# A change to a kernel

A Trainium2 kernel in Tile. Each change is traced through the code before it is run; then its result is given, and at the end why.

## The inputs

From the reference program:

~~~python
kernel_name = 'mk_gps_d2_gnn_r8_40cd40'
~~~

The reference program's inputs, by name, type and shape:

~~~text
x: float32 [1250, 512]
src: int32 [40000]
dst: int32 [40000]
edge_attr_8: float32 [40000, 8]
L0_gnn_Wq: float32 [512, 512]
L0_gnn_bq: float32 [512]
L0_gnn_Wk: float32 [512, 512]
L0_gnn_bk: float32 [512]
L0_gnn_Wv: float32 [512, 512]
L0_gnn_bv: float32 [512]
L0_gnn_Wo: float32 [512, 512]
L0_gnn_bo: float32 [512]
L0_gnn_ln_att_g: float32 [512]
L0_gnn_ln_att_b: float32 [512]
L0_gnn_ln_ff_g: float32 [512]
L0_gnn_ln_ff_b: float32 [512]
L0_gnn_W1: float32 [1024, 512]
L0_gnn_b1: float32 [1024]
L0_gnn_W2: float32 [512, 1024]
L0_gnn_b2: float32 [512]
L0_mix_Wq: float32 [512, 8, 64]
L0_mix_bq: float32 [8, 64]
L0_mix_Wk: float32 [512, 8, 64]
L0_mix_bk: float32 [8, 64]
L0_mix_Wv: float32 [512, 8, 64]
L0_mix_bv: float32 [8, 64]
L0_mix_Wo: float32 [8, 64, 512]
L0_mix_bo: float32 [512]
L0_mix_ln1_scale: float32 [512]
L0_mix_ln1_bias: float32 [512]
L0_mix_W1: float32 [512, 256]
L0_mix_b1: float32 [256]
L0_mix_W2: float32 [256, 512]
L0_mix_b2: float32 [512]
L0_mix_ln2_scale: float32 [512]
L0_mix_ln2_bias: float32 [512]
L0_ffn_ln_g: float32 [512]
L0_ffn_ln_b: float32 [512]
L0_ffn_Wq: float32 [512, 512]
L0_ffn_Wk: float32 [512, 512]
L0_ffn_Wv: float32 [512, 512]
L0_ffn_Wo: float32 [512, 512]
L0_ffn_qn_g: float32 [64]
L0_ffn_kn_g: float32 [64]
L0_ffn_gate_W: float32 [512, 8]
L0_ffn_gate_b: float32 [8]
L0_ffn_W1: float32 [8, 512, 256]
L0_ffn_b1: float32 [8, 256]
L0_ffn_W2: float32 [8, 256, 512]
L0_ffn_b2: float32 [8, 512]
L1_gnn_W_gcn: float32 [512, 512]
L1_gnn_b_gcn: float32 [512]
L1_gnn_W_dense: float32 [512, 512]
L1_gnn_b_dense: float32 [512]
L1_mix_w_qkv: float32 [1536, 512]
L1_mix_w_proj: float32 [512, 512]
L1_mix_b_proj: float32 [512]
L1_mix_w_q: float32 [8, 64]
L1_mix_w_k: float32 [8, 64]
L1_ffn_w_q: float32 [512, 512]
L1_ffn_keys: float32 [8, 256, 2, 32]
L1_ffn_weight_down_embed: float32 [8192, 512]
L1_ffn_weight_up_embed: float32 [8192, 512]
~~~

## The kernel

This version passes the check below. Parts that the changes do not touch are left out, as marked.

~~~python
import math
from contextlib import ExitStack
import numpy as np
import concourse.bass as bass
import concourse.tile as tile
from concourse import mybir
from concourse.masks import make_identity
from concourse._compat import with_exitstack
F32 = mybir.dt.float32
BF16 = mybir.dt.bfloat16
I32 = mybir.dt.int32
U32 = mybir.dt.uint32
AF = mybir.ActivationFunctionType
OP = mybir.AluOpType
AX = mybir.AxisListType
PSUM = bass.MemoryType.PSUM
DRAM = bass.MemoryType.DRAM
SYNC = mybir.DependencyInfo(mybir.DependencyClass.Sync, mybir.DependencyReason.DATA)
P = 128
N = 1250
NP = 1280
NT = NP // P
TAIL = N - (NT - 1) * P
C = 512
KC = C // P
H = 8
D = C // H
E = 40000
# ... lines 29 to 37 stand in the diff
WSHIFT = 40.0
CHUNKS = ((0, 512), (512, 512), (1024, 256))
GROUPS = ((0, 4), (4, 4), (8, 2))
NEXP = 8
TOPK = 16
NKEYS = 256
COLS = {}
for _name, _n in (
    ("mix_bq", 4), ("mix_b1", 2), ("att_g", 4), ("att_b", 4), ("gnn_bq", 4), ("gnn_bk", 4),
    ("ff_g", 4), ("ff_b", 4), ("gnn_b1", 8), ("hx_g", 4), ("hx_b", 4), ("qn_g", 1), ("kn_g", 1),
    ("moe_b1", 16), ("gcn_b", 4), ("l1_wq", 4), ("l1_wk", 4),
):
    COLS[_name] = (sum(n for _, n in COLS.values()), _n)
NCOL = sum(n for _, n in COLS.values())
MIX_ROWS = ("mix_bk", "mix_bv", "mix_bo", "ln1_s", "ln1_b", "mix_b2", "ln2_s", "ln2_b")
# ... lines 53 to 55 left out
def tile_gps_layers(ctx: ExitStack, tc: tile.TileContext, a, out):
    nc = tc.nc
    const = ctx.enter_context(tc.tile_pool(name="const", bufs=1))
    s_psum = ctx.enter_context(ExitStack())
    psum = s_psum.enter_context(tc.tile_pool(name="psum", bufs=1, space=PSUM))
    dram = ctx.enter_context(tc.tile_pool(name="dram", bufs=1, space=DRAM))
    def ps_mm(shape=(P, 512), name="mm"):
        return psum.tile(list(shape), F32, tag="mm", bufs=4, name=name)
    def ps_acc(shape=(P, 512), name="acc"):
        return psum.tile(list(shape), F32, tag="acc", bufs=2, name=name)
    def ps_tr(shape=(P, 512), name="tr"):
        return psum.tile(list(shape), F32, tag="tr", bufs=2, name=name)
    ident = const.tile([P, P], F32, name="ident")
    make_identity(nc, ident)
    ones = const.tile([P, P], F32, name="ones")
    nc.vector.memset(ones, 1.0)
# ... lines 72 to 100 stand in the diff
        nc.vector.tensor_scalar_add(w, v, eps)
        s = pool.tile(shape, F32, tag=tag + "s", name=name + "s")
        nc.scalar.activation(s, w, AF.Sqrt)
        r = pool.tile(shape, F32, tag=tag + "r", name=name + "r")
        nc.vector.reciprocal(r, s)
        nc.vector.tensor_mul(s, r, r)
        nc.vector.tensor_mul(s, s, w)
        nc.vector.tensor_scalar(s, s, -0.5, 1.5, op0=OP.mult, op1=OP.add)
        nc.vector.tensor_mul(r, r, s)
        return r
    def norm_stats(pool, x_t, eps, name):
        st = pool.tile([P, 6], F32, tag="ln_st", name=name + "st")
        nc.vector.bn_stats(st, x_t)
        mv = pool.tile([P, 2], F32, tag="ln_mv", name=name + "mv")
        nc.vector.bn_aggr(mv, st)
        return mv[:, 0:1], rsqrt(pool, mv[:, 1:2], [P, 1], eps, name)
    def norm(pool, dst, x_t, eps, name):
        m, r = norm_stats(pool, x_t, eps, name)
        nc.vector.tensor_scalar(dst, x_t, m, r, op0=OP.subtract, op1=OP.mult)
    def norm_affine(pool, dst, x_t, eps, g, b, name):
        m, r = norm_stats(pool, x_t, eps, name)
        nc.vector.scalar_tensor_tensor(dst, x_t, m, g, op0=OP.subtract, op1=OP.mult)
        nc.vector.scalar_tensor_tensor(dst, dst, r, b, op0=OP.mult, op1=OP.add)
    def transposed(dst, tiles, t, gain=None, shift=None):
        ps = ps_tr((P, KC, P))
        for c in range(KC):
            nc.tensor.transpose(ps[:, c, :], tiles[:, c * P:(c + 1) * P], ident)
        to = dst[:, :, t * P:(t + 1) * P]
        if gain is None:
            nc.any.tensor_copy(to, ps)
        else:
            for c in range(KC):
                nc.vector.tensor_scalar(to[:, c, :], ps[:, c, :], col(gain, c), col(shift, c),
                                        op0=OP.mult, op1=OP.add)
    def mm(ps, pairs):
        for i, (l, r) in enumerate(pairs):
            nc.tensor.matmul(ps, lhsT=l, rhs=r, start=i == 0, stop=i == len(pairs) - 1)
    def node_mm(ps, xT, t, w, n0=0, n1=C):
        mm(ps, [(xT[:, c, t * P:(t + 1) * P], w[:, c, n0:n1]) for c in range(xT.shape[1])])
# ... lines 140 to 145 stand in the diff
    xb_d = dram.tile([NP, C], F32, name="xb_d")
    x1_d = dram.tile([NP, C], F32, name="x1_d")
    s_xn = ctx.enter_context(ExitStack())
    pxn = s_xn.enter_context(tc.tile_pool(name="xn", bufs=1, side="right"))
    xn = pxn.tile([P, NT, C], F32, tag="xn", name="xn")
    s_edge = ctx.enter_context(ExitStack())
# ... lines 152 to 172 stand in the diff
    dst_i = edge_column("dst_i", a["dst"], 1, I32, 0)
    wgt = edge_column("wgt", a["edge_attr_8"], H, F32, -BIG)
    spare_i = pe.tile([P, G + 1], I32, name="spare_i")
    nc.gpsimd.iota(spare_i, pattern=[[P, G + 1]], base=NKEY, channel_multiplier=1)
    spare = pe.tile([P, G + 1], F32, name="spare")
    nc.vector.tensor_copy(spare, spare_i)
    key = pe.tile([P, EC], F32, name="key")
    srcf = pe.tile([P, EC], F32, name="srcf")
    nc.vector.tensor_copy(srcf, src_i)
    nc.vector.tensor_copy(key, dst_i)
    nc.vector.scalar_tensor_tensor(key, key, float(NP), srcf, op0=OP.mult, op1=OP.add)
    nc.vector.tensor_copy(key[EREM:, EF:EC], spare[EREM:, G:G + 1])
    keyrel = srcf
    nc.vector.tensor_tensor(keyrel[:, :EF].rearrange("p (s g) -> p s g", g=G),
# ... lines 187 to 192 stand in the diff
    nc.tensor.transpose(ps[:H, :], mx, ident)
    mxt = pe.tile([H, 1], F32, name="mxt")
    nc.vector.tensor_reduce(mxt, ps[:H, :], axis=AX.X, op=OP.max)
    ps = ps_tr((P, P))
    nc.tensor.matmul(ps[:, :H], lhsT=mxt[:, 0:1].to_broadcast([H, P]), rhs=ident[:H, :H],
                     start=True, stop=True)
# ... lines 199 to 246 stand in the diff
            prev, cur = (scattered[-1] if scattered else []), []
            for c in range(g):
                st = nc.gpsimd.indirect_dma_start(
                    out=adj, out_offset=bass.IndirectOffsetOnAxis(ap=idx[:, c:c + 1], axis=0),
                    in_=tot[:, c, :], in_offset=None, compute_op=OP.add)
                for x in cur:
                    tc.declare_no_dep(st.ins, x.ins, reason="rows of a group differ")
                for x in prev:
                    tc.add_manual_dep(st.ins, x.ins.name, SYNC, reason="rows of groups may agree")
                cur.append(st)
            scattered.append(cur)
            yield
    edges = scatter_edges()
    def pump(n):
# ... lines 261 to 276 stand in the diff
            else:
# ... lines 278 to 287 stand in the diff
        bke = row("mix_bk")
        nc.vector.tensor_scalar_add(bke, bke, eps)
        kp = pm.tile([P, NT, C], F32, tag="b", name="kp")
        va = pm.tile([P, NT, H, D + 1], F32, tag="c", name="va")
        nc.gpsimd.memset(va[:, :, :, D:D + 1], 1.0)
        for t in range(NT):
            ps = ps_mm()
            node_mm(ps, xnT, t, wk)
            nc.vector.tensor_tensor(kp[:, t, :], ps, bke, op=OP.add)
            nc.vector.tensor_scalar_max(kp[:, t, :], kp[:, t, :], eps)
            ps = ps_mm()
# ... lines 299 to 305 stand in the diff
                ps = ps_mm()
# ... lines 307 to 313 stand in the diff
            ps = ps_acc((P, 2, D + 1), name="kvps")
            for t in range(NT):
                n = TAIL if t == NT - 1 else P
                nc.tensor.matmul(ps, lhsT=kp[:n, t, j * P:(j + 1) * P], rhs=va[:n, t, 2 * j:2 * j + 2, :],
                                 start=t == 0, stop=t == NT - 1)
            nc.any.tensor_copy(kv[:D, j, 0, :], ps[:D, 0, :])
            nc.any.tensor_copy(kv[D:, j, 1, :], ps[D:, 1, :])
# ... lines 321 to 327 stand in the diff
        hT = pm.tile([P, KC, NP], F32, tag="a", name="hT")
        for t in range(NT):
            tc0 = slice(t * P, (t + 1) * P)
            at = pw.tile([P, H, D], F32, tag="at", name="at")
            rden = pw.tile([P, H], F32, tag="rden", name="rden")
            for i in range(2):
# ... lines 334 to 337 left out
                nc.vector.reciprocal(rden[:, 4 * i:4 * i + 4], ps[:, :, D])
                nc.vector.tensor_tensor(at[:, 4 * i:4 * i + 4, :], ps[:, :, :D],
                                        rden[:, 4 * i:4 * i + 4, None].to_broadcast([P, 4, D]), op=OP.mult)
            aT = pw.tile([P, KC, P], F32, tag="aT", name="aT")
            transposed(aT, at.rearrange("p h d -> p (h d)"), 0)
            ps = ps_mm()
            node_mm(ps, aT, 0, wo)
            nc.vector.tensor_tensor(h[:, t, :], ps, xn[:, t, :], op=OP.add)
# ... lines 346 to 359 stand in the diff
            node_mm(ps, hid, t, w2)
            f = pw.tile([P, C], F32, tag="f", name="f")
            nc.vector.tensor_tensor(f, ps, h[:, t, :], op=OP.add)
            nc.vector.tensor_tensor(f, f, row("mix_b2"), op=OP.add)
# ... lines 364 to 370 stand in the diff
            for j in range(4):
                nc.tensor.matmul(ps[D:D + 1, j, :], lhsT=mx[:, 4 * i + j:4 * i + j + 1], rhs=ident,
                                 start=True, stop=True)
            nc.scalar.activation(qt[D:D + 1, 4 * i:4 * i + 4, :], ps[D:D + 1], AF.Copy, scale=-1.0)
    def weighted_values(pool, qt, kT, va, groups, weigh, name):
        att = pool.tile([P, H, D], F32, tag="att", name=name)
        n_tiles = sum(n for _, n in groups)
        for i in range(2):
            acc = ps_acc((P, 4, D + 1), name="av")
            for j in range(4):
                hd = 4 * i + j
                done = 0
                for gi, (d0, dn) in enumerate(groups):
                    ps = ps_mm((P, 4, P), name="st")
                    for k in range(dn):
                        nc.tensor.matmul(ps[:, k, :], lhsT=kT[:, hd, (d0 + k) * P:(d0 + k + 1) * P],
                                         rhs=qt[:, hd, :], start=True, stop=True)
                    e = pool.tile([P, 4, P], F32, tag="e", name="e", bufs=3)
                    nc.scalar.activation(e[:, :dn], ps[:, :dn], AF.Exp, scale=0.125)
                    w = weigh(e, hd, gi, d0, dn)
                    for k in range(dn):
                        nc.tensor.matmul(acc[:, j, :], lhsT=w[:, k, :], rhs=va[:, d0 + k, hd, :],
                                         start=done == 0, stop=done == n_tiles - 1)
                        done += 1
            den = pool.tile([P, 4], F32, tag="den", name="den")
            nc.vector.tensor_copy(den, acc[:, :, D])
            nc.vector.scalar_tensor_tensor(den, den, 0.0, den, op0=OP.is_equal, op1=OP.add)
            rden = pool.tile([P, 4], F32, tag="rden", name="rden")
            nc.vector.reciprocal(rden, den)
            nc.vector.tensor_tensor(att[:, 4 * i:4 * i + 4, :], acc[:, :, :D],
                                    rden[:, :, None].to_broadcast([P, 4, D]), op=OP.mult)
        return att.rearrange("p h d -> p (h d)")
    def half(e):
        return slice(e * D, (e + 1) * D)
    s_gkv = ctx.enter_context(ExitStack())
    pg = s_gkv.enter_context(tc.tile_pool(name="gkv", bufs=1))
    kT = pg.tile([P, KC, NP], F32, name="kT")
    va = pg.tile([P, NT, C], F32, name="gva")
    with tc.tile_pool(name="gqkv", bufs=2) as pq:
        gbv = rows_bc(pq, a["gnn_rows"][0:2], 2, name="gbv")
        wk = load_w(pq, "gnn_WkT", KC, C, bufs=3)
        wq = load_w(pq, "gnn_WqT", KC, C, bufs=3)
        wv = load_w(pq, "gnn_WvT", KC, C, bufs=3)
# ... lines 414 to 421 left out
        for c0, cn in CHUNKS:
# ... lines 423 to 441 left out
    SW = 256
    adj_v = adj[0:NKEY, :].rearrange("(d s) c -> d (s c)", s=NP)
    with (tc.tile_pool(name="gatt", bufs=1) as pa, tc.tile_pool(name="gattw", bufs=2) as pw,
          tc.tile_pool(name="gpsum", bufs=1, space=PSUM) as psum):
        def ps_pair(name):
            return psum.tile([P, 2, 512], F32, tag="pair", bufs=2, name=name)
        def ps_one(shape=(P, 512), dt=F32, name="one"):
            return psum.tile(list(shape), dt, tag="one", bufs=1, name=name)
        wo = load_w(pa, "gnn_WoT", KC, C)
        svs = [pa.tile([P, KC, 2, D], BF16, name=f"gsv{i}") for i in range(2)]
        for sv in svs:
# ... lines 453 to 460 left out
        spread = pa.tile([P, KC, P], F32, name="gspread")
# ... lines 462 to 476 left out
        def find_max(s0, slabs):
            q = pw.tile([P, KC, SW], F32, tag="q", name="q")
            nc.scalar.dma_start(q, q_d[:, :, s0:s0 + SW])
            sh = pw.tile([P, KC, SW], BF16, tag="sh", name="sh")
            for i in range(SW // P):
                t = s0 // P + i
                mine = slice(i * P, (i + 1) * P)
                cnt = pa.tile([P, NP], F32, name="cnt")
                none = pw.tile([P, NP], BF16, tag="none", name="none")
                mxc = pw.tile([P, H, len(CHUNKS)], F32, tag="mxc", name="mxc")
                for g, (d0, dn) in enumerate(GROUPS):
                    ps = ps_one((P, 4, P), name="cntps")
                    for k in range(dn):
                        nc.tensor.transpose(ps[:, k, :], slabs[d0 + k][:, mine, H], ident)
                    to = slice(d0 * P, (d0 + dn) * P)
                    nc.scalar.copy(cnt[:, to], ps.rearrange("p d x -> p (d x)")[:, :dn * P])
                    nc.vector.tensor_scalar(none[:, to], cnt[:, to], 0.0, -BIG, op0=OP.is_equal, op1=OP.mult)
                    for m in range(KC):
                        st = ps_pair("sc")
                        for e in range(2):
                            nc.tensor.matmul(st[:, e, :dn * P], lhsT=q[half(e), m, mine],
                                             rhs=kT[half(e), m, to], start=True, stop=True)
                        for e in range(2):
                            junk = pw.tile([P, 512], BF16, tag="junk", name="junk")
                            nc.vector.tensor_tensor_reduce(
                                out=junk[:, :dn * P], in0=st[:, e, :dn * P], in1=none[:, to], scale=1.0,
                                scalar=LOWEST, op0=OP.add, op1=OP.max,
                                accum_out=mxc[:, 2 * m + e, g:g + 1])
                nc.scalar.dma_start(cnt_d[t * P:(t + 1) * P, :], cnt)
                mx = pw.tile([P, H], F32, tag="mx", name="mx")
                nc.vector.tensor_reduce(mx, mxc, axis=AX.X, op=OP.max)
                nc.vector.scalar_tensor_tensor(mx, mx, -0.1 * BIG, mx, op0=OP.is_gt, op1=OP.mult)
                sv = svs[i]
                hi = sv[:, :, :, 0]
                mv = mx.rearrange("p (m e) -> p m e", m=KC)
                nc.vector.tensor_scalar_mul(hi, mv, -1.0)
                nc.vector.scalar_tensor_tensor(sv[:, :, :, 1], mv, -1.0, hi, op0=OP.mult, op1=OP.subtract)
                pt = ps_one((P, KC, P), BF16, "shT")
                for m in range(KC):
                    nc.tensor.transpose(pt[:, m, :], sv[:, m].rearrange("p e d -> p (e d)"), identb)
                nc.scalar.copy(sh[:, :, mine], pt)
            return q, sh
        def attend(s0, slabs, q, sh):
            avs = [psum.tile([P, 2, SW], F32, tag="av", bufs=2, name="av") for _ in range(2)]
            dn = psum.tile([P, SW], F32, tag="dn", bufs=1, name="dn")
            for d in range(0, NT, 2):
                for g in range(2):
                    exs = []
                    for i in range(2):
                        m = 2 * g + i
                        st = ps_pair("st")
# ... lines 528 to 531 left out
                        for k in range(2):
                            for e in range(2):
                                nc.tensor.matmul(st[:, e, k * SW:(k + 1) * SW],
                                                 lhsT=kT[half(e), m, (d + k) * P:(d + k + 1) * P],
                                                 rhs=q[half(e), m, :], start=False, stop=k == 1,
                                                 skip_group_check=True)
                        ex = pw.tile([P, 2, SW, 2], F32, tag="ex", name="ex", bufs=3)
# ... lines 539 to 544 left out
                    for i in range(2):
                        for k in range(2):
                            for e in range(2):
                                hd = 2 * (2 * g + i) + e
                                nc.tensor.matmul(avs[g][half(e), i, :],
                                                 lhsT=va[:, d + k, hd * D:(hd + 1) * D], rhs=exs[i][:, k, :, e],
                                                 start=d + k == 0 and i == 0, stop=d + k == NT - 1,
                                                 skip_group_check=True)
# ... lines 553 to 559 left out
            rd = pw.tile([P, SW], F32, tag="rd", name="rd")
# ... lines 561 to 563 left out
            attT = pa.tile([P, KC, SW], F32, name="attT")
            for m in range(KC):
                bc = ps_one(name="bc")
                nc.tensor.matmul(bc[:, :SW], lhsT=spread[:, m, :], rhs=rd, start=True, stop=True)
                bs = pw.tile([P, SW], F32, tag="bs", name="bs")
# ... lines 569 to 580 left out
        for s0 in range(0, NP, SW):
# ... lines 582 to 586 left out
            if nxt:
                qsh = find_max(s0 + SW, slabs)
    s_gkv.close()
    psum = s_psum.enter_context(tc.tile_pool(name="psum2", bufs=1, space=PSUM))
    pxn = ctx.enter_context(tc.tile_pool(name="xn2", bufs=1))
    X = ctx.enter_context(tc.tile_pool(name="X", bufs=1)).tile([P, NT, C], F32, name="X")
    with tc.tile_pool(name="gff", bufs=1) as pf, tc.tile_pool(name="gffw", bufs=2) as pw:
        w1 = load_w(pf, "gnn_W1T", KC, 1024, tag="w1")
        w2 = load_w(pf, "gnn_W2T", 8, C, tag="w2")
        zT = pf.tile([P, KC, NP], F32, name="zT2")
        for t in range(NT):
            nc.sync.dma_start(X[:, t, :], x1_d[t * P:(t + 1) * P, :])
            z = pw.tile([P, C], F32, tag="z", name="z")
            norm(pw, z, X[:, t, :], 1e-5, "lnf")
            transposed(zT, z, t, "ff_g", "ff_b")
        for c0, cn in CHUNKS:
            hT = pw.tile([P, 8, 512], F32, tag="hT", name="hT")
            for m in range(8):
                ps = ps_mm()
                chan_mm(ps[:, :cn], w1, m, zT, c0, cn)
                nc.scalar.activation(hT[:, m, :cn], ps[:, :cn], AF.Silu, bias=col("gnn_b1", m))
            for t in range(c0 // P, (c0 + cn) // P):
                xm = pw.tile([P, C], F32, tag="xm", name="xm", bufs=3)
                nc.scalar.dma_start(xm, xm_d[t * P:(t + 1) * P, :])
                ps = ps_mm()
                node_mm(ps, hT, t - c0 // P, w2)
                nc.vector.tensor_tensor(X[:, t, :], ps, X[:, t, :], op=OP.add)
# ... lines 614 to 633 stand in the diff
                ss = pw.tile([P, H], F32, tag="ss", name="ss")
                nc.vector.tensor_reduce(ss, sq.rearrange("p (h d) -> p h d", h=H), axis=AX.X, op=OP.add)
                r = rsqrt(pw, ss, [P, H], 1e-12, name, tag="l2")
# ... lines 637 to 692 stand in the diff
            eb2 = pf.tile([NEXP, C], F32, name="eb2")
            nc.sync.dma_start(eb2, a["L0_ffn_b2"])
            gate = pf.tile([P, NT, NEXP], F32, name="gate")
            for t in range(NT):
                ps = ps_tr((P, NEXP))
                node_mm(ps, yT, t, gw, 0, NEXP)
                nc.vector.tensor_tensor(gate[:, t, :], ps, gb[:, 0, :], op=OP.add)
            gr = pf.tile([P, NT], F32, name="gr")
            nc.vector.tensor_reduce(gr, gate, axis=AX.X, op=OP.max)
            nc.vector.tensor_tensor(gate, gate, gr[:, :, None].to_broadcast([P, NT, NEXP]), op=OP.subtract)
            nc.scalar.activation(gate, gate, AF.Exp)
            nc.vector.tensor_reduce(gr, gate, axis=AX.X, op=OP.add)
            nc.vector.reciprocal(gr, gr)
            nc.vector.tensor_tensor(gate, gate, gr[:, :, None].to_broadcast([P, NT, NEXP]), op=OP.mult)
            for t in range(NT):
                ps = ps_tr((P, P))
                nc.tensor.transpose(ps[:NEXP, :], gate[:, t, :], ident)
                gT = pw.tile([NEXP, P], F32, tag="gT", name="gT")
                nc.any.tensor_copy(gT, ps[:NEXP, :])
                ps = ps_mm()
                nc.tensor.matmul(ps, lhsT=gT, rhs=eb2, start=True, stop=True)
                nc.vector.tensor_tensor(X[:, t, :], X[:, t, :], ps, op=OP.add)
            for e in range(NEXP):
                w1 = pw.tile([P, KC, 256], F32, tag="w1", name="w1", bufs=3)
                nc.sync.dma_start(w1, a["L0_ffn_W1"][e].rearrange("(c p) o -> p c o", p=P))
                w2 = pw.tile([P, 2, C], F32, tag="w2", name="w2", bufs=3)
# ... lines 719 to 731 left out
    with tc.tile_pool(name="l1", bufs=1) as pl, tc.tile_pool(name="l1w", bufs=2) as pw:
# ... lines 733 to 738 left out
        xs = pxn.tile([P, NT, C], F32, tag="xn", name="xs")
# ... lines 740 to 748 left out
        ps = ps_mm()
# ... lines 750 to 821 left out
        cn = NP // 5
        for c0 in range(0, NP, cn):
# ... lines 824 to 828 left out
        ps = ps_tr((P, NT))
# ... lines 830 to 835 left out
        for c0, cn in CHUNKS:
# ... lines 837 to 847 left out
    with tc.tile_pool(name="peer", bufs=1) as pl, tc.tile_pool(name="peerw", bufs=2) as pw:
        wq = load_w(pl, "L1_ffn_w_q", KC, C, tag="wq")
# ... lines 850 to 861 left out
            qT = pw.tile([P, KC, P], F32, tag="qT", name="qT")
# ... lines 863 to 879 left out
            sc = pw.tile([P, H, TOPK, TOPK], F32, tag="sc", name="sc")
# ... lines 881 to 893 left out
                ex = pw.tile([P, NKEYS], F32, tag="ex", name="ex")
# ... lines 895 to 924 left out
    def half(x):
        y = np.zeros((P, 1), np.float32)
        y[:D, 0] = x
        return y
    cols = {
        "mix_bq": chan(i["L0_mix_bq"]), "mix_b1": chan(i["L0_mix_b1"]),
        "att_g": chan(i["L0_gnn_ln_att_g"]), "att_b": chan(i["L0_gnn_ln_att_b"]),
        "gnn_bq": chan(i["L0_gnn_bq"]), "gnn_bk": chan(i["L0_gnn_bk"]),
        "ff_g": chan(i["L0_gnn_ln_ff_g"]), "ff_b": chan(i["L0_gnn_ln_ff_b"]),
        "gnn_b1": chan(i["L0_gnn_b1"]), "hx_g": chan(i["L0_ffn_ln_g"]), "hx_b": chan(i["L0_ffn_ln_b"]),
# ... lines 935 to 978 left out
~~~

## The check

Each version is built for the chip and then run in the instruction-level simulator with its race detector on. The run must end, and the outputs must be finite and agree with the reference within bounds. A version can fail by a data race, a semaphore race, a deadlock, NaN or inf, wrong values, a read of memory that it has not written, or a refusal by the build. The simulator fills memory that was never written with NaN and refuses most reads of bytes that still belong to an earlier tile. Tile gives a tile its slot at its first write; tiles of one tag take their slots in the order in which the code first writes them, while other ready work may be reordered; a deadlock over slots is found when the kernel is built.

## Change 1, to the kernel above

~~~diff
--- before.py
+++ after.py
@@ -29,9 +29,10 @@
 EF = E // P
 EC = EF + 1
 EREM = E - EF * P
-G = 4
+G = 8
 CH = H + 1
 NKEY = NP * NP
+NG = -(-EC // G)
 NROW = NKEY + (G + 1) * P
 BIG = 1.0e30
 LOWEST = -3.0e38
@@ -72,29 +73,33 @@
     diff = const.tile([P, P], F32, name="diff")
     nc.gpsimd.iota(diff, pattern=[[1, P]], base=0, channel_multiplier=-1,
                    allow_small_or_imprecise_dtypes=True)
-    before = const.tile([P, P], BF16, name="before")
-    nc.vector.tensor_scalar(before, diff, 0.0, None, op0=OP.is_gt)
     tri_t = const.tile([P, P], F32, name="tri_t")
     nc.vector.tensor_scalar(tri_t, diff, 0.0, None, op0=OP.is_ge)
     identb = const.tile([P, P], BF16, name="identb")
     nc.vector.tensor_copy(identb, ident)
     onesb = const.tile([P, P], BF16, name="onesb")
     nc.vector.memset(onesb, 1.0)
+    spread = const.tile([P, 2, P], F32, name="spread")
+    nc.vector.memset(spread, 0.0)
+    for i in range(2):
+        for e in range(2):
+            r = 64 * i + 32 * e
+            nc.vector.memset(spread[r:r + 1, i, e * D:(e + 1) * D], 1.0)
     cmask = const.tile([P, P], F32, name="cmask")
     nc.vector.tensor_scalar(cmask, diff, 0.0, -BIG, op0=OP.is_gt, op1=OP.mult)
     cols = const.tile([P, NCOL], F32, name="cols")
-    nc.sync.dma_start(cols, a["cols"])
+    nc.scalar.dma_start(cols, a["cols"])
     def col(name, j=0, n=1, p0=0, p1=P):
         c0 = COLS[name][0] + j
         return cols[p0:p1, c0:c0 + n]
-    def rows_bc(pool, src, n, width=C, name="rows"):
+    def rows_bc(pool, src, n, width=C, name="rows", eng=nc.sync):
         t = pool.tile([P, n, width], F32, name=name)
-        nc.sync.dma_start(t.rearrange("p r c -> p (r c)"),
+        eng.dma_start(t.rearrange("p r c -> p (r c)"),
                           bass.AP(tensor=src.tensor, offset=src.offset, ap=[[0, P], [1, n * width]]))
         return t
-    def load_w(pool, name, kc, n, tag="w", bufs=None):
+    def load_w(pool, name, kc, n, tag="w", bufs=None, eng=nc.sync):
         t = pool.tile([P, kc, n], F32, tag=tag, name=name, bufs=bufs)
-        nc.sync.dma_start(t, a[name].rearrange("(c p) o -> p c o", p=P))
+        eng.dma_start(t, a[name].rearrange("(c p) o -> p c o", p=P))
         return t
     def rsqrt(pool, v, shape, eps, name, tag="rs"):
         w = pool.tile(shape, F32, tag=tag + "w", name=name + "w")
@@ -140,6 +145,7 @@
     def chan_mm(ps, w, m, xT, c0, cn):
         mm(ps, [(w[:, c, m * P:(m + 1) * P], xT[:, c, c0:c0 + cn]) for c in range(xT.shape[1])])
     adj = dram.tile([NROW, CH], F32, name="adj")
+    key_d = dram.tile([EC, P], F32, name="key_d")
     cnt_d = dram.tile([NP, NP], F32, name="cnt_d")
     q_d = dram.tile([P, KC, NP], F32, name="q_d")
     xm_d = dram.tile([NP, C], F32, name="xm_d")
@@ -152,21 +158,21 @@
     pe = s_edge.enter_context(tc.tile_pool(name="edge", bufs=1, side="right"))
     s_tmp = ctx.enter_context(ExitStack())
     ptmp = s_tmp.enter_context(tc.tile_pool(name="edgetmp", bufs=1, side="right"))
-    zrow = ptmp.tile([P, 1773], F32, name="zrow")
+    zrow = ptmp.tile([P, 1800], F32, name="zrow")
     nc.gpsimd.memset(zrow, 0.0)
-    per = NROW * CH // P
-    adj_p = adj.rearrange("(p r) c -> p (r c)", p=P)
-    step = 13 * 1773
-    for z0 in range(0, per, step):
-        nc.scalar.dma_start(adj_p[:, z0:z0 + step].rearrange("p (a f) -> p a f", f=1773),
-                            zrow[:, None, :].to_broadcast([P, 13, 1773]))
+    adj_p = adj[0:NKEY, :].rearrange("(p r) c -> p (r c)", p=P)
+    step = 16 * 1800
+    for z0 in range(0, NKEY * CH // P, step):
+        nc.sync.dma_start(adj_p[:, z0:z0 + step].rearrange("p (a f) -> p a f", f=1800),
+                            zrow[:, None, :].to_broadcast([P, 16, 1800]))
+    nc.sync.dma_start(adj[NKEY:NROW, :].rearrange("(p r) c -> p (r c)", p=P), zrow[:, :(G + 1) * CH])
     def edge_column(name, src, width, dt, fill):
         t = ptmp.tile([P, EC, width] if width > 1 else [P, EC], dt, name=name)
         nc.vector.memset(t[:, EF], fill) if width > 1 else nc.vector.memset(t[:, EF:EC], fill)
-        nc.sync.dma_start(t[:, :EF], src[0:EF * P].rearrange(
+        nc.scalar.dma_start(t[:, :EF], src[0:EF * P].rearrange(
             "(p j) k -> p j k" if width > 1 else "(p j) -> p j", j=EF))
         tail = src[EF * P:E]
-        nc.sync.dma_start(t[:EREM, EF] if width > 1 else t[:EREM, EF:EC],
+        nc.scalar.dma_start(t[:EREM, EF] if width > 1 else t[:EREM, EF:EC],
                           tail if width > 1 else tail[:, None])
         return t
     src_i = edge_column("src_i", a["src"], 1, I32, 0)
@@ -187,6 +193,13 @@
                             key[:, :EF].rearrange("p (s g) -> p s g", g=G),
                             spare[:, None, :G].to_broadcast([P, EF // G, G]), op=OP.subtract)
     nc.vector.tensor_tensor(keyrel[:, EF:EC], key[:, EF:EC], spare[:, 0:1], op=OP.subtract)
+    for c0 in range(0, EC, P):
+        cn = min(P, EC - c0)
+        ps = ps_tr((P, P))
+        nc.tensor.transpose(ps[:cn, :], key[:, c0:c0 + cn], ident)
+        kt = ptmp.tile([P, P], F32, tag="kt", name="kt", bufs=2)
+        nc.vector.tensor_copy(kt[:cn], ps[:cn, :])
+        nc.scalar.dma_start(key_d[c0:c0 + cn, :], kt[:cn])
     mx = pe.tile([P, H], F32, name="mx")
     nc.vector.tensor_reduce(mx, wgt.rearrange("p j h -> p h j"), axis=AX.X, op=OP.max)
     ps = ps_tr((P, P))
@@ -199,48 +212,45 @@
     nc.vector.tensor_scalar(mx, ps[:, :H], -1.0, WSHIFT, op0=OP.mult, op1=OP.add)
     nc.vector.tensor_tensor(wgt, wgt, mx[:, None, :].to_broadcast([P, EC, H]), op=OP.add)
     nc.scalar.activation(wgt, wgt, AF.Exp)
-    W3 = 3 * CH + 1
+    W3 = 3 * CH
     w3 = pe.tile([P, EC, W3], BF16, name="w3")
     nc.gpsimd.memset(w3, 0.0)
     nc.gpsimd.memset(w3[:, :, H:H + 1], 1.0)
-    nc.gpsimd.memset(w3[:, :, W3 - 1:W3], 1.0)
     for i in range(3):
         part = w3[:, :, i * CH:i * CH + H]
         nc.vector.tensor_copy(part, wgt)
         if i < 2:
             nc.vector.tensor_tensor(wgt, wgt, part, op=OP.subtract)
+    upto = pe.tile([P, G, P], BF16, name="upto")
+    nc.vector.memset(upto, 1.0)
+    nc.vector.tensor_scalar(upto[:, G - 1, :], diff, 0.0, None, op0=OP.is_le)
     s_tmp.close()
     pew = s_edge.enter_context(tc.tile_pool(name="edgew", bufs=2, side="right"))
     scattered = []
     def scatter_edges():
         for c0 in range(0, EC, G):
             g = min(G, EC - c0)
-            ps = ps_tr((P, G, P), name="keyrow")
-            for c in range(g):
-                nc.tensor.transpose(ps[:, c, :], key[:, c0 + c:c0 + c + 1].to_broadcast([P, P]), ident)
             kr = pew.tile([P, G * P], F32, name="kr")
-            nc.scalar.copy(kr[:, :g * P], ps.rearrange("p c x -> p (c x)")[:, :g * P])
-            eq = pew.tile([P, G * G, P], BF16, name="eq")
-            for c in range(g):
-                nc.vector.tensor_scalar(
-                    eq[:, c * G:c * G + g, :].rearrange("p c x -> p (c x)"), kr[:, :g * P],
-                    key[:, c0 + c:c0 + c + 1], None, op0=OP.is_equal)
-            eqb = pew.tile([P, G, P], BF16, name="eqb")
-            nc.vector.tensor_tensor(eqb[:, :g], eq[:, 0:(g - 1) * (G + 1) + 1:G + 1, :],
-                                    before[:, None, :].to_broadcast([P, g, P]), op=OP.mult)
+            queue = nc.scalar if c0 < 2 * G else nc.sync
+            queue.dma_start(kr[:, :g * P],
+                            bass.AP(tensor=key_d.tensor, offset=key_d.offset + c0 * P, ap=[[0, P], [1, g * P]]))
+            cnt = pew.tile([P, G], F32, name="before")
             acc = ps_acc((P, G, W3), name="pairs")
             for c in range(g):
-                nc.tensor.matmul(acc[:, c, W3 - 1:W3], lhsT=eqb[:, c, :], rhs=w3[:, c0 + c, W3 - 1:W3],
-                                 start=True, stop=False, skip_group_check=True)
-                for k in range(g):
-                    n = W3 if k < c else W3 - 1
-                    nc.tensor.matmul(acc[:, c, :n], lhsT=eq[:, k * G + c, :], rhs=w3[:, c0 + k, :n],
-                                     start=False, stop=k == g - 1, skip_group_check=True)
+                n = (c + 1) * P
+                eq = pew.tile([P, G * P], BF16, name="eq", bufs=2)
+                nc.vector.scalar_tensor_tensor(
+                    eq[:, :n], kr[:, :n], key[:, c0 + c:c0 + c + 1],
+                    upto[:, G - 1 - c:, :].rearrange("p c x -> p (c x)"), op0=OP.is_equal, op1=OP.mult,
+                    accum_out=cnt[:, c:c + 1])
+                for k in range(c + 1):
+                    nc.tensor.matmul(acc[:, k, :], lhsT=eq[:, k * P:(k + 1) * P], rhs=w3[:, c0 + c, :],
+                                     start=c == 0, stop=c == g - 1, skip_group_check=True)
             tot = pew.tile([P, G, CH], F32, name="tot", bufs=4)
-            nc.vector.tensor_reduce(tot[:, :g], acc[:, :g, :3 * CH].rearrange("p c (t n) -> p c n t", t=3),
+            nc.vector.tensor_reduce(tot[:, :g], acc[:, :g].rearrange("p c (t n) -> p c n t", t=3),
                                     axis=AX.X, op=OP.add)
             row = pew.tile([P, G], F32, name="row")
-            nc.vector.scalar_tensor_tensor(row[:, :g], acc[:, :g, W3 - 1], 0.0, keyrel[:, c0:c0 + g],
+            nc.vector.scalar_tensor_tensor(row[:, :g], cnt[:, :g], 1.0, keyrel[:, c0:c0 + g],
                                            op0=OP.is_equal, op1=OP.mult)
             idx = pew.tile([P, G], I32, name="idx", bufs=4)
             nc.vector.tensor_tensor(idx[:, :g], row[:, :g], spare[:, :g], op=OP.add)
@@ -261,16 +271,18 @@
         for _ in range(n):
             next(edges, None)
     with tc.tile_pool(name="mix", bufs=1) as pm, tc.tile_pool(name="mixw", bufs=2) as pw:
-        rows = rows_bc(pm, a["mix_rows"], len(MIX_ROWS), name="mixrows")
+        nc.vector.memset(xn[:, NT - 1, :], 0.0)
+        for t in range(NT):
+            n = TAIL if t == NT - 1 else P
+            nc.sync.dma_start(xn[:n, t, :], a["x"][t * P:t * P + n, :])
+        wk = load_w(pm, "L0_mix_Wk", KC, C, bufs=3, eng=nc.scalar)
+        wv = load_w(pm, "L0_mix_Wv", KC, C, bufs=3, eng=nc.scalar)
+        rows = rows_bc(pm, a["mix_rows"], len(MIX_ROWS), name="mixrows", eng=nc.scalar)
         def row(name):
             return rows[:, MIX_ROWS.index(name), :]
-        wq = load_w(pm, "L0_mix_Wq", KC, C, bufs=3)
-        wk = load_w(pm, "L0_mix_Wk", KC, C, bufs=3)
-        wv = load_w(pm, "L0_mix_Wv", KC, C, bufs=3)
         xnT = pm.tile([P, KC, NP], F32, tag="a", name="xnT")
-        x_ts = {}
         def load_x(t):
-            x_t = pw.tile([P, C], F32, tag="x_t", name="x_t", bufs=3)
+            x_t = pw.tile([P, C], F32, tag="x_t", name="x_t")
             if t == NT - 1:
                 nc.vector.memset(x_t, 0.0)
                 nc.sync.dma_start(x_t[:TAIL], a["x"][t * P:N, :])
@@ -278,10 +290,9 @@
                 nc.sync.dma_start(x_t, a["x"][t * P:(t + 1) * P, :])
             return x_t
         for t in range(NT):
-            x_t = load_x(t)
-            norm(pw, xn[:, t, :], x_t, 1e-5, "ln0")
+            norm(pw, xn[:, t, :], xn[:, t, :], 1e-5, "ln0")
             transposed(xnT, xn[:, t, :], t)
-        pump(2)
+        pump(1)
         eps = 1e-3
         bqe = pm.tile([P, KC], F32, name="bqe")
         nc.vector.tensor_scalar_add(bqe, col("mix_bq", 0, 4), eps)
@@ -299,7 +310,8 @@
             node_mm(ps, xnT, t, wv)
             nc.vector.tensor_tensor(va[:, t, :, :D], ps.rearrange("p (h d) -> p h d", h=H),
                                     row("mix_bv").rearrange("p (h d) -> p h d", h=H), op=OP.add)
-            pump(2)
+            pump(1)
+        wq = load_w(pm, "L0_mix_Wq", KC, C, bufs=3)
         qpT = pm.tile([P, KC, NP], F32, tag="d", name="qpT")
         for c0, cn in CHUNKS:
             for m in range(KC):
@@ -307,7 +319,7 @@
                 chan_mm(ps[:, :cn], wq, m, xnT, c0, cn)
                 nc.vector.tensor_scalar(qpT[:, m, c0:c0 + cn], ps[:, :cn], bqe[:, m:m + 1], eps,
                                         op0=OP.add, op1=OP.max)
-            pump(3)
+            pump(2)
         kv = pm.tile([P, KC, 2, D + 1], F32, name="kv")
         nc.gpsimd.memset(kv, 0.0)
         for j in range(KC):
@@ -321,7 +333,6 @@
             pump(1)
         wo = load_w(pm, "L0_mix_Wo", KC, C, bufs=3)
         w1 = load_w(pm, "L0_mix_W1", KC, 256, bufs=3)
-        w2 = load_w(pm, "L0_mix_W2", 2, C, bufs=3)
         b2b = rows_bc(pm, a["gnn_rows"][2:3], 1, name="gnn_b2")[:, 0, :]
         nc.vector.tensor_tensor(b2b, row("ln2_b"), b2b, op=OP.add)
         h = pm.tile([P, NT, C], F32, tag="b", name="h")
@@ -346,14 +357,15 @@
             nc.vector.tensor_tensor(h[:, t, :], h[:, t, :], row("mix_bo"), op=OP.add)
             norm_affine(pw, h[:, t, :], h[:, t, :], 1e-6, row("ln1_s"), row("ln1_b"), "ln1")
             transposed(hT, h[:, t, :], t)
-            pump(2)
+            pump(1)
+        w2 = load_w(pm, "L0_mix_W2", 2, C, bufs=3)
         hid = pm.tile([P, 2, NP], F32, tag="c", name="hid")
         for c0, cn in CHUNKS:
             for m in range(2):
                 ps = ps_mm()
                 chan_mm(ps[:, :cn], w1, m, hT, c0, cn)
                 nc.scalar.activation(hid[:, m, c0:c0 + cn], ps[:, :cn], AF.Relu, bias=col("mix_b1", m))
-            pump(2)
+            pump(1)
         for t in range(NT):
             x_t = load_x(t)
             ps = ps_mm()
@@ -364,7 +376,7 @@
             norm_affine(pw, f, f, 1e-6, row("ln2_s"), b2b, "ln2")
             nc.vector.tensor_tensor(f, f, x_t, op=OP.add)
             nc.sync.dma_start(xm_d[t * P:(t + 1) * P, :], f)
-            pump(2)
+            pump(1)
     def shift_row(pool, qt, mx):
         for i in range(2):
             ps = ps_tr((P, 4, P), name="shift")
@@ -614,20 +626,29 @@
                 nc.vector.tensor_tensor(X[:, t, :], X[:, t, :], xm, op=OP.add)
     with tc.tile_pool(name="fy", bufs=1) as py:
         yT = py.tile([P, KC, NP], F32, name="yT")
-        with tc.tile_pool(name="fatt", bufs=1) as pf, tc.tile_pool(name="fattw", bufs=2) as pw:
-            wk = load_w(pf, "L0_ffn_Wk", KC, C, tag="wk")
-            wv = load_w(pf, "L0_ffn_Wv", KC, C, tag="wv")
-            wq = load_w(pf, "L0_ffn_Wq", KC, C, tag="wq")
-            wo = load_w(pf, "L0_ffn_Wo", KC, C, tag="wo")
+        s_psum.close()
+        with (tc.tile_pool(name="fatt", bufs=1) as pf, tc.tile_pool(name="fattw", bufs=2) as pw,
+              tc.tile_pool(name="fpsum", bufs=1, space=PSUM) as psum):
+            def ps_pair(name):
+                return psum.tile([P, 2, 512], F32, tag="pair", bufs=2, name=name)
+            wk = load_w(pf, "L0_ffn_Wk", KC, C, bufs=3)
+            wv = load_w(pf, "L0_ffn_Wv", KC, C, bufs=3)
+            wq = load_w(pf, "L0_ffn_Wq", KC, C, bufs=3)
             gains = pf.tile([P, 2], F32, name="gains")
-            nc.vector.tensor_scalar_mul(gains, col("qn_g", 0, 2), 8.0)
+            g0 = COLS["qn_g"][0]
+            for e in range(2):
+                nc.sync.dma_start(gains[e * D:(e + 1) * D, :], a["cols"][:D, g0:g0 + 2])
+            nc.vector.tensor_scalar_mul(gains, gains, 8.0)
             hxT = pxn.tile([P, KC, NP], F32, tag="xn", name="hxT")
-            kT = pf.tile([D + 1, H, NP], F32, name="fkT")
-            nc.gpsimd.memset(kT[D:D + 1], 1.0)
-            va = pf.tile([P, NT, H, D + 1], F32, name="fva")
-            nc.gpsimd.memset(va[:, :, :, D:D + 1], 1.0)
+            qT = pf.tile([P, KC, NP], F32, name="fqT")
+            kT = pf.tile([P, KC, NP], F32, name="fkT")
+            va = pf.tile([P, NT, C], F32, name="fva")
+            sh = pf.tile([P, KC, NP], BF16, name="fsh")
+            svs = [pf.tile([P, KC, 2, D], BF16, name=f"fsv{i}") for i in range(2)]
+            for sv in svs:
+                nc.gpsimd.memset(sv, 0.0)
             def unit_heads(dst, t, w, gain, name):
-                ps = ps_mm()
+                ps = psum.tile([P, C], F32, tag="mm", bufs=1, name="mm")
                 node_mm(ps, hxT, t, w)
                 sq = pw.tile([P, C], F32, tag="sq", name="sq")
                 nc.scalar.activation(sq, ps, AF.Square)
@@ -637,56 +658,118 @@
                 u = pw.tile([P, H, D], F32, tag="u", name="u")
                 nc.vector.tensor_tensor(u, ps.rearrange("p (h d) -> p h d", h=H),
                                         r[:, :, None].to_broadcast([P, H, D]), op=OP.mult)
-                for i in range(2):
-                    pt = ps_tr((P, 4, P), name="ut")
-                    for j in range(4):
-                        nc.tensor.transpose(pt[:D, j, :], u[:, 4 * i + j, :], ident)
-                    nc.scalar.activation(dst[:D, 4 * i:4 * i + 4, :], pt[:D], AF.Copy, scale=gain)
+                pt = ps_pair("ut")
+                for m in range(KC):
+                    nc.tensor.transpose(pt[:, 0, m * P:(m + 1) * P],
+                                        u[:, 2 * m:2 * m + 2, :].rearrange("p h d -> p (h d)"), ident)
+                nc.scalar.activation(dst[:, :, t * P:(t + 1) * P],
+                                     pt[:, 0, :].rearrange("p (m n) -> p m n", m=KC), AF.Copy, scale=gain)
             for t in range(NT):
                 z = pw.tile([P, C], F32, tag="z", name="z")
                 norm(pw, z, X[:, t, :], 1e-5, "lna")
                 norm(pw, z, z, 1e-5, "lnb")
-                transposed(hxT, z, t, "hx_g", "hx_b")
-                unit_heads(kT[:, :, t * P:(t + 1) * P], t, wk, gains[:D, 1:2], "kn")
-                ps = ps_mm()
-                node_mm(ps, hxT, t, wv)
-                nc.any.tensor_copy(va[:, t, :, :D], ps.rearrange("p (h d) -> p h d", h=H))
-            for t in range(NT):
-                qt = pw.tile([D + 1, H, P], F32, tag="qt", name="qt")
-                unit_heads(qt, t, wq, gains[:D, 0:1], "qn")
-                groups = [(d0, min(4, t + 1 - d0)) for d0 in range(0, t + 1, 4)]
-                mxc = pw.tile([P, H, len(groups) + 1], F32, tag=f"mxc{len(groups)}", name="mxc")
-                for hd in range(H):
-                    for i, (d0, dn) in enumerate(groups):
+                pt = ps_pair("hx")
+                for c in range(KC):
+                    nc.tensor.transpose(pt[:, 0, c * P:(c + 1) * P], z[:, c * P:(c + 1) * P], ident)
+                for c in range(KC):
+                    nc.vector.tensor_scalar(hxT[:, c, t * P:(t + 1) * P], pt[:, 0, c * P:(c + 1) * P],
+                                            col("hx_g", c), col("hx_b", c), op0=OP.mult, op1=OP.add)
+                ps = ps_pair("v")
+                node_mm(ps[:, 0, :], hxT, t, wv)
+                nc.scalar.copy(va[:, t, :], ps[:, 0, :])
+                unit_heads(kT, t, wk, gains[:, 1:2], "kn")
+                unit_heads(qT, t, wq, gains[:, 0:1], "qn")
+            wo = load_w(pf, "L0_ffn_Wo", KC, C, bufs=3)
+            def half(e):
+                return slice(e * D, (e + 1) * D)
+            def find_max(t):
+                groups = [(k0, min(512, (t + 1) * P - k0)) for k0 in range(0, (t + 1) * P, 512)]
+                ng = len(groups) + 1
+                mxc = pw.tile([P, H, ng], F32, tag=f"mxc{ng}", name="mxc")
+                for m in range(KC):
+                    for i, (k0, kn) in enumerate(groups):
+                        st = ps_pair("sc")
+                        for e in range(2):
+                            nc.tensor.matmul(st[:, e, :kn], lhsT=qT[half(e), m, t * P:(t + 1) * P],
+                                             rhs=kT[half(e), m, k0:k0 + kn], start=True, stop=True)
                         last = i == len(groups) - 1
-                        ps = ps_mm()
-                        nc.tensor.matmul(ps[:, :dn * P], lhsT=qt[:D, hd, :],
-                                         rhs=kT[:D, hd, d0 * P:(d0 + dn) * P], start=True, stop=True)
-                        n = (dn - 1 if last else dn) * P
+                        n = kn - P if last else kn
                         if n:
-                            nc.vector.tensor_reduce(mxc[:, hd, i:i + 1], ps[:, :n], axis=AX.X, op=OP.max)
+                            nc.vector.tensor_reduce(mxc[:, 2 * m:2 * m + 2, i], st[:, :, :n],
+                                                    axis=AX.X, op=OP.max)
                         if last:
-                            junk = pw.tile([P, P], BF16, tag="junk", name="junk")
-                            to = [len(groups)] if n else [i, len(groups)]
-                            for x in to:
-                                nc.vector.tensor_tensor_reduce(
-                                    out=junk, in0=ps[:, n:n + P], in1=cmask, scale=1.0, scalar=LOWEST,
-                                    op0=OP.add, op1=OP.max, accum_out=mxc[:, hd, x:x + 1])
+                            for e in range(2):
+                                junk = pw.tile([P, P], BF16, tag="junk", name="junk")
+                                for x in ([ng - 1] if n else [i, ng - 1]):
+                                    nc.vector.tensor_tensor_reduce(
+                                        out=junk, in0=st[:, e, n:kn], in1=cmask, scale=1.0, scalar=LOWEST,
+                                        op0=OP.add, op1=OP.max, accum_out=mxc[:, 2 * m + e, x:x + 1])
                 mx = pw.tile([P, H], F32, tag="mx", name="mx")
                 nc.vector.tensor_reduce(mx, mxc, axis=AX.X, op=OP.max)
-                shift_row(pw, qt, mx)
-                def weigh(e, hd, gi, d0, dn):
-                    if d0 + dn == t + 1:
-                        nc.vector.scalar_tensor_tensor(e[:, dn - 1, :], e[:, dn - 1, :], 2.0, tri_t,
-                                                       op0=OP.min, op1=OP.mult)
-                    return e
-                att = weighted_values(pw, qt, kT, va, groups, weigh, "fatt")
-                aT = pw.tile([P, KC, P], F32, tag="aT", name="aT")
-                transposed(aT, att, 0)
-                ps = ps_mm((P, KC, P))
+                sv = svs[t % 2]
+                hi = sv[:, :, :, 0]
+                mv = mx.rearrange("p (m e) -> p m e", m=KC)
+                nc.vector.tensor_scalar_mul(hi, mv, -1.0)
+                nc.vector.scalar_tensor_tensor(sv[:, :, :, 1], mv, -1.0, hi, op0=OP.mult, op1=OP.subtract)
+                pt = psum.tile([P, KC, P], BF16, tag="mm", bufs=1, name="shT")
                 for m in range(KC):
-                    chan_mm(ps[:, m, :], wo, m, aT, 0, P)
-                nc.any.tensor_copy(yT[:, :, t * P:(t + 1) * P], ps)
+                    nc.tensor.transpose(pt[:, m, :], sv[:, m].rearrange("p e d -> p (e d)"), identb)
+                nc.scalar.copy(sh[:, :, t * P:(t + 1) * P], pt)
+            def attend(c0, cn):
+                attT = pw.tile([P, KC, 512], F32, tag="attT", name="attT", bufs=1)
+                jn = (c0 + cn) // P
+                for g in range(2):
+                    av = [psum.tile([P, 512], F32, tag="av", bufs=2, name="av") for _ in range(2)]
+                    dn = psum.tile([P, 512], F32, tag="dn", bufs=1, name="dn")
+                    for j in range(jn):
+                        s0 = max(c0, j * P)
+                        n = c0 + cn - s0
+                        es = []
+                        for i in range(2):
+                            m = 2 * g + i
+                            st = ps_pair("st")
+                            for e in range(2):
+                                nc.tensor.matmul(st[:, e, :n], lhsT=kT[half(e), m, j * P:(j + 1) * P],
+                                                 rhs=qT[half(e), m, s0:s0 + n], start=True, stop=False)
+                            for e in range(2):
+                                nc.tensor.matmul(st[:, e, :n], lhsT=onesb[half(e), :],
+                                                 rhs=sh[half(e), m, s0:s0 + n], start=False, stop=True)
+                            ex = pw.tile([P, 2, 512], F32, tag="ex", name="ex", bufs=4)
+                            nc.scalar.activation(ex[:, :, :n], st[:, :, :n], AF.Exp, scale=0.125)
+                            if s0 == j * P:
+                                nc.vector.scalar_tensor_tensor(
+                                    ex[:, :, :P], ex[:, :, :P], 2.0,
+                                    tri_t[:, None, :].to_broadcast([P, 2, P]), op0=OP.min, op1=OP.mult)
+                            es.append(ex)
+                        to = slice(s0 - c0, cn)
+                        for i in range(2):
+                            for e in range(2):
+                                hd = 2 * (2 * g + i) + e
+                                nc.tensor.matmul(av[i][half(e), to], lhsT=va[:, j, hd * D:(hd + 1) * D],
+                                                 rhs=es[i][:, e, :n], start=j == 0, stop=j == jn - 1)
+                        for i in range(2):
+                            for e in range(2):
+                                r = 64 * i + 32 * e
+                                nc.tensor.matmul(dn[r:r + 32, to], lhsT=ones[:, :32], rhs=es[i][:, e, :n],
+                                                 start=j == 0, stop=j == jn - 1)
+                    rd = pw.tile([P, 512], F32, tag="rd", name="rd")
+                    nc.vector.reciprocal(rd[:, :cn], dn[:, :cn])
+                    for i in range(2):
+                        bc = psum.tile([P, 512], F32, tag="mm", bufs=1, name="bc")
+                        nc.tensor.matmul(bc[:, :cn], lhsT=spread[:, i, :], rhs=rd[:, :cn],
+                                         start=True, stop=True)
+                        bs = pw.tile([P, 512], F32, tag="bs", name="bs")
+                        nc.scalar.copy(bs[:, :cn], bc[:, :cn])
+                        nc.vector.tensor_tensor(attT[:, 2 * g + i, :cn], av[i][:, :cn], bs[:, :cn], op=OP.mult)
+                for m in range(KC):
+                    ps = ps_pair("y")
+                    chan_mm(ps[:, 0, :cn], wo, m, attT, 0, cn)
+                    nc.vector.tensor_copy(yT[:, m, c0:c0 + cn], ps[:, 0, :cn])
+            for c0, cn in CHUNKS:
+                for t in range(c0 // P, (c0 + cn) // P):
+                    find_max(t)
+                attend(c0, cn)
+        psum = s_psum.enter_context(tc.tile_pool(name="psum2", bufs=1, space=PSUM))
         with tc.tile_pool(name="moe", bufs=1) as pf, tc.tile_pool(name="moew", bufs=2) as pw:
             gw = load_w(pf, "L0_ffn_gate_W", KC, NEXP, tag="gw")
             gb = rows_bc(pf, a["L0_ffn_gate_b"], 1, NEXP, name="gb")
~~~

### Trace

1. The hunks in order.
- Constants: G 4→8, NG added, NROW follows G.
- Const pool: `before` removed; `spread` [P,2,P] added; `cols` loaded on scalar; `eng` arguments added.
- DRAM tile `key_d` [EC,P].
- Zero fill of `adj` in new pieces; edge loads on scalar.
- Keys transposed through tag "tr" and `kt`, then stored in `key_d`.
- W3 28→27; `upto`; the pair matching is rewritten around `kr`, `eq`, `cnt` and PSUM `acc`.
- Mix: x goes straight into `xn`; weight order on tag "w"; pump counts.
- FFN attention: `s_psum` closed, pool `fpsum`, new `find_max`/`attend`, `psum2` entered again.

2. Sizes. EF = 312, EC = 313, EREM = 64, and 312/8 = 39, so `EF // G` divides. NKEY*CH/P = 115200 and step = 28800: four fills, z0 = 0, 28800, 57600, 86400. The spare part has 9*128 rows, 9 per partition, giving 81 elements, which is `(G + 1) * CH`. Every byte of `adj` is zeroed.

3. Does every read row of `key_d` get written? c0 = 0, 128, 256 give cn = 128, 128, 57, and `ps[:cn, :]` becomes `kt[:cn]`. Rows 0..312 are written. The last `kr` load reads row 312 only. Padding keys were copied from `spare[EREM:, G]` before the transposes. The load names `key_d.tensor`, so it names the DRAM tile that was stored to; nothing printed separates them. This closes.

4. Is the pair matching right? For c = 0, n = 128 and `upto[:, 7:, :]` is the triangle x <= p. For c = 3, n = 512, `upto[:, 4:]` gives three blocks of ones and the triangle. For c = 7 all eight blocks are used. `cnt` counts equal keys up to and including the edge itself, so `cnt == 1` marks the first. `acc[:, k]` sums equal edges at or after the edge of column k. The first one therefore holds the full group sum.

5. Is `start=c == 0` enough for eight regions? `acc` is 8*27*4 = 864 bytes, one bank. The only start is c = 0, k = 0; its output has 128 partitions. The Trainium skill (PSUM) states that such a matmul clears the written bits of the whole bank over the quadrants it writes, and that a later matmul without the flag overwrites where the bit is clear. Region 1 is first written at c = 1, region 7 at c = 7; both overwrite. The last group has g = 1, start and stop both true. Sound.

6. Index rows: for c0 = 312 a padding edge has keyrel 1024, index NKEY+1024+p, at most NKEY+1151, below NROW. Duplicates go to `spare[:, c]`, distinct within a group. Groups number 40; the pumps of the mix block total 1+10+6+4+10+3+10 = 44, so all are emitted.

7. Mix. `xn[:, NT - 1]` is zeroed first, then 98 rows are loaded; `norm` in place reads statistics before writing. Tag "w" has 3 slots: wk, wv, wq, then wo, w1, w2. wo follows the last use of wk, w2 follows wq's last use. No slot cycle. SBUF: `eq` and `eqb` shrink, `kr` grows by 4096 bytes, `upto` adds 2048, while `x_t` loses one 2048-byte buffer and `eqb` frees 2048; no material growth.

8. PSUM in the FFN. After `s_psum.close()` the pool `fpsum` holds "pair" 2*2, "mm" 1, "av" 2, "dn" 1: 8 banks. `st[:, e, :]` puts the two row tiles in separate banks. `av[i][half(e), to]` and `dn[r:r + 32, to]` use separate quadrants; at j = 0 `to` covers the full width because s0 = c0. For chunk (512,512), j = 5: s0 = 640, n = 384, `to` = 128..512, and bits there are already set. Causal masking applies to the first 128 columns when s0 == j*P. These agree.

9. Gains: `a["cols"][:D, g0:g0 + 2]` fills both halves, and qn_g and kn_g are neighbours in COLS. `svs` is zeroed before rows 0 and 1 of each head are written. `sh` is written by `find_max` for each t of the chunk before `attend` reads it.

10. Who writes the bytes behind `spread[:, i, :]` in the new `attend`? The const tile is created as `spread = const.tile([P, 2, P], F32, name="spread")` at function level. The gatt block, also in the body of `tile_gps_layers` and not inside a nested def, has `spread = pa.tile([P, KC, P], F32, name="gspread")`. That assignment rebinds the same Python variable. No printed line after it rebinds `spread` to the const tile, and the FFN hunk is given in full for this region and assigns none.

11. Follow it. The new `attend` is a closure called after the gatt `with` has ended, so it looks up `spread` and gets gspread, shape [128,4,128]. Index i = 0, 1 is legal for that shape, so no shape error stops it. Its pool `gatt` has closed; `gff`, `xn2`, `X`, `fy` and `fatt` pools were opened since, on space freed by `gkv` and `gatt`. The matmul `lhsT=spread[:, i, :]` thus reads a released tile, whose bytes may belong to later tiles such as X or the FFN weights. The gatt `attend` itself is served correctly, since it wants gspread.

12. Could the read be harmless? Whether an intact gspread would serve is not shown, with its filling lines left out; the pool is closed in any case. Nothing keeps the bytes, so the read meets memory that no live tile of that name owns.

13. Weighing. The edge path, the zero region in `acc`, the slots and the banks hold. The name `spread` is captured by the gatt tile on every schedule, with first use at the first chunk of the FFN `attend`. The forecast is a refused read through a released tile; a slot cycle at build or plain wrong values are the less likely forms of the same fault.

Verdict before the run: it reads memory that it has not written, or goes out of bounds (chance of passing: 6 in 100).

### Result

The version deadlocked.

~~~text
DeadlockException: Deadlock detected!
Tile xm_9195 (needed by I-9196, InstDMACopy from kernel.py::622) is waiting for a slot of tag 'xm' (without tag= or offset=, a tile's tag is its name) of pool 'gffw' (bufs=3); all of that tag's slots are held by xm_9156, xm_9169, xm_9182.
Tile tr_8916 (needed by I-8917, InstMatmult from kernel.py::132) is waiting for a slot of tag 'tr' (without tag= or offset=, a tile's tag is its name) of pool 'psum2' (bufs=2); all of that tag's slots are held by tr_8864, tr_8890.
Tile lnfmv_9007 (needed by I-9008, InstBNStatsAggregate from kernel.py::120) is waiting for a slot of tag 'ln_mv' of pool 'gffw' (bufs=2); all of that tag's slots are held by lnfmv_8955, lnfmv_8981.
Tile lnfst_9057 (needed by I-9058, InstBNStats from kernel.py::118) is waiting for a slot of tag 'ln_st' of pool 'gffw' (bufs=2); all of that tag's slots are held by lnfst_9005, lnfst_9031.
Tile z_8952 (needed by I-8967, InstTensorScalarPtr from kernel.py::124) is waiting for a slot of tag 'z' (without tag= or offset=, a tile's tag is its name) of pool 'gffw' (bufs=2); all of that tag's slots are held by z_8900, z_8926.
If the tiles on a line above must be live at the same time, raise bufs= for their tag or give some of them another tag.
  line 1058, in kernel: with tile.TileContext(nc) as tc:
~~~

## Trying a fix

Steps 10 and 11 found the captured name `spread`. The late use delays `gspread`'s release, likely blocking `zT2` in its space: tr_8864 and tr_8890 stay full, stalling I-8917; xm, z, ln_st and ln_mv queue behind. The constant needs its own name, at definition and use.

~~~diff
--- before.py
+++ after.py
@@ -80,10 +80,10 @@
     onesb = const.tile([P, P], BF16, name="onesb")
     nc.vector.memset(onesb, 1.0)
-    spread = const.tile([P, 2, P], F32, name="spread")
-    nc.vector.memset(spread, 0.0)
+    fspread = const.tile([P, 2, P], F32, name="fspread")
+    nc.vector.memset(fspread, 0.0)
     for i in range(2):
         for e in range(2):
             r = 64 * i + 32 * e
-            nc.vector.memset(spread[r:r + 1, i, e * D:(e + 1) * D], 1.0)
+            nc.vector.memset(fspread[r:r + 1, i, e * D:(e + 1) * D], 1.0)
     cmask = const.tile([P, P], F32, name="cmask")
     nc.vector.tensor_scalar(cmask, diff, 0.0, -BIG, op0=OP.is_gt, op1=OP.mult)
@@ -757,5 +757,5 @@
                     for i in range(2):
                         bc = psum.tile([P, 512], F32, tag="mm", bufs=1, name="bc")
-                        nc.tensor.matmul(bc[:, :cn], lhsT=spread[:, i, :], rhs=rd[:, :cn],
+                        nc.tensor.matmul(bc[:, :cn], lhsT=fspread[:, i, :], rhs=rd[:, :cn],
                                          start=True, stop=True)
                         bs = pw.tile([P, 512], F32, tag="bs", name="bs")
~~~

With `fspread` bound once, the FFN matmul reads the constant tile and `gspread` has no accessor after its own block, so its space can be released before the later pools. No tile is added and no size changes. The deadlock may have hidden a later fault: the `key_d` load through a hand-built pattern, or the partial-width accumulation in `av` and `dn`. Their printed arithmetic agrees, so a pass is likely. Chance of passing: 85 in 100.

The patched version passed the check.

The run confirms that with the name `fspread` the build and the check succeed, with the rest of the change in place; the patched version was not run on a chip. The patch cures the fault for the check and gives up no part of the change and no overlap. Whether the blocked `zT2` lay on the bytes of `gspread` rests on placement that is not printed, and the run does not settle it. No second place to mend shows.

## Why change 1 failed

The deciding rule is one of Tile's: a tile's release depends on all its accessors. The FFN matmul was one of the accessors of gspread, so leaving the `with` of pool `gatt` could not free its bytes. FFN attention needs X, and X needs the `gff` phase, so a `gff` tile placed on those bytes closes a cycle. Before the change gspread had no reader in FFN attention.

On a chip. The build stops while the instructions are being ordered, so no program exists and nothing reaches a chip.

The trace in hindsight. Step 11 went wrong at "reads a released tile, whose bytes may belong to later tiles", and step 12 at "Nothing keeps the bytes". Both assumed, unchecked, that leaving the `with` frees the memory. The late read postpones the release, and a later tile that wants the bytes waits instead of overwriting them.

The dependency could have been followed in print: `transposed(zT, z, t, "ff_g", "ff_b")` leads through `hT` to X, X feeds `hxT`, and `hxT` leads to the new `attend`, which alone lets gspread go. The check also says that a deadlock over slots is found when the kernel is built, before any read. Step 13 took its forecast of a refused read from those two steps; it named "a slot cycle at build" but ranked it lower without tracing it. The recounts of step 2 (four fills of 28800) and step 6 (44 pumps in the mix block for 40 groups) hold.

To carry over. When a change adds a read of a function-level name, in a closure or not, look for a rebinding of that name between the intended assignment and the read, above all to a tile of a pool that closes before the read. In Tile such a read delays the tile's release, so check whether anything the read depends on needs that memory.
